# A change to a kernel

A Trainium2 kernel in Tile. Each change is traced through the code before it is run; then its result is given, and at the end why.

## The inputs

From the reference program:

~~~python
kernel_name = 'mk_xattn_seq_d4_seqx_r4_b4bd35'
~~~

The reference program's inputs, by name, type and shape:

~~~text
x: float32 [4, 512, 512]
ctx_2048: float32 [4, 512, 512]
mask_Bx1xSxS2_ff0: float32 [4, 1, 512, 512]
mask_BxS2_ik0: int32 [4, 512]
L0_xattn_Wq: float32 [512, 512]
L0_xattn_bq: float32 [512]
L0_xattn_Wk: float32 [512, 128]
L0_xattn_bk: float32 [128]
L0_xattn_Wv: float32 [512, 128]
L0_xattn_bv: float32 [128]
L0_xattn_Wo: float32 [512, 512]
L0_xattn_bo: float32 [512]
L0_xattn_gamma: float32 [512]
L0_xattn_beta: float32 [512]
L1_xattn_ln1_w: float32 [512]
L1_xattn_ln1_b: float32 [512]
L1_xattn_ln2_w: float32 [512]
L1_xattn_ln2_b: float32 [512]
L1_xattn_maa_x: float32 [512]
L1_xattn_maa_w: float32 [512]
L1_xattn_maa_k: float32 [512]
L1_xattn_maa_v: float32 [512]
L1_xattn_maa_r: float32 [512]
L1_xattn_maa_g: float32 [512]
L1_xattn_maa_w1: float32 [512, 160]
L1_xattn_maa_w2: float32 [5, 32, 512]
L1_xattn_time_decay: float32 [512]
L1_xattn_decay_w1: float32 [512, 64]
L1_xattn_decay_w2: float32 [64, 512]
L1_xattn_faaaa: float32 [32, 16, 1]
L1_xattn_Wr: float32 [512, 512]
L1_xattn_Wk: float32 [512, 512]
L1_xattn_Wv: float32 [512, 512]
L1_xattn_Wg: float32 [512, 512]
L1_xattn_Wo: float32 [512, 512]
L1_xattn_gn_w: float32 [512]
L1_xattn_gn_b: float32 [512]
L1_xattn_fmaa_k: float32 [512]
L1_xattn_fmaa_r: float32 [512]
L1_xattn_fWk: float32 [512, 512]
L1_xattn_fWr: float32 [512, 512]
L1_xattn_fWv: float32 [512, 512]
L2_xattn_ln1_w: float32 [512]
L2_xattn_ln1_b: float32 [512]
L2_xattn_ln2_w: float32 [512]
L2_xattn_ln2_b: float32 [512]
L2_xattn_maa_x: float32 [512]
L2_xattn_maa_w1: float32 [512, 160]
L2_xattn_maa_w2: float32 [5, 32, 512]
L2_xattn_maa_stack: float32 [5, 512]
L2_xattn_time_decay: float32 [512]
L2_xattn_decay_w1: float32 [512, 64]
L2_xattn_decay_w2: float32 [64, 512]
L2_xattn_faaaa: float32 [32, 16]
L2_xattn_Wr: float32 [512, 512]
L2_xattn_Wk: float32 [512, 512]
L2_xattn_Wv: float32 [512, 512]
L2_xattn_Wg: float32 [512, 512]
L2_xattn_Wo: float32 [512, 512]
L2_xattn_gn_w: float32 [512]
L2_xattn_gn_b: float32 [512]
L2_xattn_ffn_maa_k: float32 [512]
L2_xattn_ffn_maa_r: float32 [512]
L2_xattn_ffn_Wk: float32 [512, 512]
L2_xattn_ffn_Wr: float32 [512, 512]
L2_xattn_ffn_Wv: float32 [512, 512]
L3_xattn_q_w: float32 [512, 512]
L3_xattn_q_b: float32 [512]
L3_xattn_kv_w: float32 [512, 1024]
L3_xattn_kv_b: float32 [1024]
L3_xattn_out_w: float32 [512, 512]
L3_xattn_out_b: float32 [512]
L3_xattn_postnorm_w: float32 [512]
L3_xattn_mlp_w1: float32 [512, 2048]
L3_xattn_mlp_b1: float32 [2048]
L3_xattn_mlp_w2: float32 [2048, 512]
L3_xattn_mlp_b2: float32 [512]
~~~

## The kernel

This version passes the check below. Parts that the changes do not touch are left out, as marked.

~~~python
from contextlib import ExitStack
import concourse.bass as bass
import concourse.tile as tile
from concourse import mybir
from concourse._compat import with_exitstack
from concourse.masks import make_identity
F32 = mybir.dt.float32
I32 = mybir.dt.int32
AF = mybir.ActivationFunctionType
ALU = mybir.AluOpType
AX = mybir.AxisListType
PSUM = bass.MemoryType.PSUM
P = 128
B, L, C = 4, 512, 512
KC = C // P
LT = L // P
HS = 16
TS = 256
BUFS = {"mix": 4, "cx": 3}
NW = 4
NVEC = 15
(V_MAAX, V_MAA, V_DECAY, V_LN1W, V_LN1B, V_GNW, V_GNB, V_LN2W, V_LN2B, V_FK, V_FR) = (
# ... lines 23 to 25 left out
def tile_xattn_rwkv_perceiver(ctx: ExitStack, tc: tile.TileContext, t: dict, out: bass.AP):
    nc = tc.nc
    const = ctx.enter_context(tc.tile_pool(name="const", bufs=1))
    xpool = ctx.enter_context(tc.tile_pool(name="xres", bufs=1))
    wpool = ctx.enter_context(tc.tile_pool(name="w", bufs=NW))
    ident = const.tile([P, P], F32, name="ident")
    make_identity(nc, ident)
    mhalf = const.tile([P, TS // 4], F32, name="mhalf")
    nc.gpsimd.memset(mhalf, -0.5)
    def group_mask(n, name):
        g = P // n
        m = const.tile([P, n], F32, name=name)
        nc.gpsimd.memset(m, 1.0)
        nc.gpsimd.affine_select(
            out=m, in_=m, compare_op=ALU.is_ge, fill=0.0, base=0, pattern=[[-g, n]], channel_multiplier=1
        )
        nc.gpsimd.affine_select(
            out=m, in_=m, compare_op=ALU.is_ge, fill=0.0, base=g - 1, pattern=[[g, n]], channel_multiplier=-1
        )
        return m
    mask16 = group_mask(8, "mask16")
    xn = [[xpool.tile([P, C], F32, name=f"x_{b}_{lt}") for lt in range(LT)] for b in range(B)]
    def load_w(src, name):
        w = wpool.tile([P, KC, C], F32, tag="w", name=name)
        nc.sync.dma_start(w, src.rearrange("(k p) n -> p k n", p=P))
        return w
    def row_bcast(pool, src, n, name):
        r = pool.tile([P, n], F32, name=name)
        nc.sync.dma_start(r, src[None, :].to_broadcast([P, n]))
        return r
    def mm(ps, pairs):
        for i, (lhsT, rhs) in enumerate(pairs):
            nc.tensor.matmul(ps, lhsT, rhs, start=(i == 0), stop=(i == len(pairs) - 1))
    def inv_sqrt(pool, var, n, scale, eps, tag):
        r = pool.tile([P, n], F32, tag=tag, name=tag)
        nc.vector.tensor_scalar(r, var, scale, eps, ALU.mult, ALU.add)
        nc.gpsimd.tensor_tensor(r, r, mhalf[:, :n], ALU.pow)
        return r
    def layer_norm(pool, tiles, eps, dst):
        n = len(tiles)
        mv = pool.tile([P, n, 2], F32, tag="ln_mv", name="ln_mv")
        for i, x in enumerate(tiles):
            st = pool.tile([P, 6], F32, tag="ln_st", name="ln_st", bufs=2)
            nc.vector.bn_stats(st, x)
            nc.vector.bn_aggr(mv[:, i, :], st)
        rstd = inv_sqrt(pool, mv[:, :, 1], n, 1.0, eps, "ln_rs")
        for i, x in enumerate(tiles):
            nc.vector.tensor_scalar(dst[i], x, mv[:, i, 0:1], rstd[:, i : i + 1], ALU.subtract, ALU.mult)
    def layer0():
        NG, NKV, HD = 4, 8, 16
        NR = 4
        with (
            tc.tile_pool(name="l0c", bufs=1) as cp,
            tc.tile_pool(name="l0b", bufs=2) as bp,
            tc.tile_pool(name="l0s", bufs=2) as sp,
            tc.tile_pool(name="l0ps", bufs=6, space=PSUM) as ps_s,
            tc.tile_pool(name="l0pt", bufs=1, space=PSUM) as ps_t,
            tc.tile_pool(name="l0po", bufs=1, space=PSUM) as ps_o,
        ):
            wk = cp.tile([P, KC, P], F32, name="wk")
            nc.sync.dma_start(wk, t["L0_Wk"].rearrange("(k p) n -> p k n", p=P))
            bk = cp.tile([P, 1], F32, name="bk")
            nc.sync.dma_start(bk, t["L0_bk"][:, None])
            bq = cp.tile([P, NG], F32, name="bq")
            nc.sync.dma_start(bq, t["L0_bq"])
            wq = wv = wo = bv = bo = gamma = beta = None
            par = mask16.rearrange("p (r a) -> p a r", a=2)
            pm2 = cp.tile([P, 2], F32, name="pm2")
            nc.vector.tensor_reduce(pm2, par, AX.X, ALU.add)
            bkm = cp.tile([P, 2], F32, name="bkm")
            nc.vector.tensor_scalar(bkm, pm2, bk, None, ALU.mult)
            one2 = cp.tile([P, 2], F32, name="one2")
            first = ident.rearrange("p (r a c) -> p a r c", a=2, c=HD)[:, :, :, 0]
            nc.vector.tensor_reduce(one2, first, AX.X, ALU.add)
            for a in range(2):
                nc.vector.tensor_tensor(bkm[:, a : a + 1], bkm[:, a : a + 1], one2[:, 1 - a : 2 - a], ALU.add)
            nc.vector.tensor_scalar(bq, bq, 0.25, None, ALU.mult)
            mxs = cp.tile([P, 2, LT, P], F32, name="mxs")
            nc.gpsimd.memset(mxs, 0.0)
            st = {}
            def loads(b):
                nonlocal wq, wv, bv
                d = st[b] = {"q": [None] * NG, "nm": [None] * LT, "nmT": [None] * LT, "o2": None}
                cT = d["cT"] = bp.tile([P, KC, L], F32, tag="cT", name="cT", bufs=1)
                nc.sync.dma_start(cT, t["ctxT"][:, b * L : (b + 1) * L].rearrange("(k p) n -> p k n", p=P))
                yield
                if wq is None:
                    wq = load_w(t["L0_Wq"], "l0_wq")
                xT = d["xT"] = bp.tile([P, KC, L], F32, tag="xT", name="xT", bufs=1)
                nc.sync.dma_start(xT, t["xT"][:, b * L : (b + 1) * L].rearrange("(k p) n -> p k n", p=P))
                if wv is None:
                    wv = cp.tile([P, KC, P], F32, name="wv")
                    nc.sync.dma_start(wv, t["L0_Wv"].rearrange("(k p) n -> p k n", p=P))
                    bv = row_bcast(cp, t["L0_bv"], P, "bv")
                yield
            def mask(b, lt):
                nm = st[b]["nm"][lt] = bp.tile([P, L], F32, tag="nm", name="nm", bufs=5)
                nc.sync.dma_start(nm, t["mask0"][b, 0, lt * P : (lt + 1) * P, :])
            def residual(b):
                nonlocal wo, bo, gamma, beta
                if wo is None:
                    wo = load_w(t["L0_Wo"], "l0_wo")
                    bo = row_bcast(cp, t["L0_bo"], C, "bo")
                    gamma = row_bcast(cp, t["L0_gamma"], C, "gamma")
                    beta = row_bcast(cp, t["L0_beta"], C, "beta")
                for lt in range(LT):
                    nc.sync.dma_start(xn[b][lt], t["x"][b, lt * P : (lt + 1) * P, :])
            def keys(b):
                d = st[b]
                km = d["km"] = bp.tile([P, 2, L], F32, tag="km", name="km")
                pk = ps_s.tile([P, L], F32, tag="s", name="pk")
                mm(pk, [(wk[:, k, :], d["cT"][:, k, :]) for k in range(KC)])
                for a in range(2):
                    nc.scalar.activation(
                        km[:, a, :], pk, AF.Identity, bias=bkm[:, a : a + 1], scale=pm2[:, a : a + 1]
                    )
            def vals(b):
                d = st[b]
                vp = d["vp"] = bp.tile([P, LT, NKV, 2 * HD], F32, tag="vp", name="vp")
                nc.gpsimd.memset(vp, 0.0)
                nc.gpsimd.memset(vp[:, :, :, HD : HD + 1], 1.0)
                pv = ps_s.tile([P, LT, NKV, HD], F32, tag="s", name="pv")
                for s in range(LT):
                    mm(
                        pv[:, s].rearrange("p h d -> p (h d)"),
                        [(d["cT"][:, k, s * P : (s + 1) * P], wv[:, k, :]) for k in range(KC)],
                    )
                for s in range(LT):
                    nc.vector.tensor_tensor(
                        vp[:, s, :, :HD], pv[:, s], bv.rearrange("p (h d) -> p h d", d=HD), ALU.add
                    )
            def query(b, g):
                d = st[b]
                q = d["q"][g] = bp.tile([P, L], F32, tag="q", name="q", bufs=3)
                pq = ps_s.tile([P, L], F32, tag="s", name="pq")
                mm(pq, [(wq[:, k, g * P : (g + 1) * P], d["xT"][:, k, :]) for k in range(KC)])
                nc.scalar.activation(q, pq, AF.Identity, bias=bq[:, g : g + 1], scale=0.25)
            def maskT(b, s):
                d = st[b]
                pt = ps_s.tile([P, L], F32, tag="s", name="ptm")
                for lt in range(LT):
                    nc.tensor.transpose(pt[:, lt * P : (lt + 1) * P], d["nm"][lt][:, s * P : (s + 1) * P], ident)
                nmT = d["nmT"][s] = bp.tile([P, L], F32, tag="nmT", name="nmT", bufs=5)
                nc.scalar.copy(nmT, pt)
            def scores(u):
                b, g, a, lt = u
                d = st[b]
                ps = []
                for r in range(NR):
                    rs = slice(32 * r, 32 * r + 32)
                    psc = ps_s.tile([P, L], F32, tag="s", name="psc")
                    nc.tensor.matmul(
                        psc,
                        d["q"][g][rs, lt * P : (lt + 1) * P],
                        d["km"][rs, a, :],
                        start=True,
                        stop=True,
                        tile_position=(32 * r, 0),
                    )
                    ps.append(psc)
                for r in range(NR):
                    sc = sp.tile([P, L], F32, tag="sc", name="sc", bufs=2)
                    c = 32 * r + HD * (1 - a)
                    nc.vector.tensor_tensor_reduce(
                        sc, ps[r], d["nm"][lt], 1.0, -3.0e38, ALU.add, ALU.max, mxs[:, a, lt, c : c + 1]
                    )
            def lowered(u):
                b, g, a, _ = u
                d = st[b]
                pt = ps_t.tile([P, LT, P], F32, tag="t", name="pmx")
                for lt in range(LT):
                    nc.tensor.transpose(pt[:, lt, :], mxs[:, a, lt, :], ident)
                q2 = d["q2"] = sp.tile([P, L], F32, tag="q2", name="q2")
                nc.vector.tensor_tensor(q2, d["q"][g], pt.rearrange("p l q -> p (l q)"), ALU.subtract)
            def turned(u, s, aT):
                b, g, a, _ = u
                d = st[b]
                w = sp.tile([P, NR, L], F32, tag="aT", name="aT", bufs=5)
                aT.append(w)
                nmT = d["nmT"][s]
                n = 1
                for r in range(NR):
                    rs = slice(32 * r, 32 * r + 32)
                    pst = ps_s.tile([P, L], F32, tag="s", name="pst")
                    nc.tensor.matmul(
                        pst,
                        d["km"][rs, a, s * P : (s + 1) * P],
                        d["q2"][rs, :],
                        start=True,
                        stop=True,
                        tile_position=(32 * r, 0),
                    )
                    if r < n:
                        nc.vector.tensor_tensor(w[:, r, :], pst, nmT, ALU.add)
                    else:
                        nc.scalar.copy(w[:, r, :], pst)
                nc.gpsimd.tensor_tensor(
                    w[:, n:, :], w[:, n:, :], nmT[:, None, :].to_broadcast([P, NR - n, L]), ALU.add
                )
            def weights(s, aT):
                w = aT[s].rearrange("p r l -> p (r l)")
                nc.scalar.activation(w, w, AF.Exp)
            def values(u, aT, po, ss):
                b, g, a, _ = u
                for s in ss:
                    for r in range(NR):
                        nc.tensor.matmul(
                            po[32 * r : 32 * r + 32, :],
                            st[b]["vp"][:, s, 2 * r + a, :],
                            aT[s][:, r, :],
                            start=(s == 0),
                            stop=(s == LT - 1),
                            tile_position=(0, 32 * r),
                        )
            def outputs(u, po):
                b, g, a, _ = u
                d = st[b]
                o1 = sp.tile([P, L], F32, tag="o1", name="o1")
                nc.scalar.copy(o1, po)
                yield
                if d["o2"] is None:
                    d["o2"] = [
                        sp.tile([P, NR, 2, NG, HD], F32, tag="o2", name="o2", bufs=2 * LT) for _ in range(LT)
                    ]
                pn = ps_t.tile([P, LT, NR, 2 * HD], F32, tag="t", name="pn")
                for lt in range(LT):
                    nc.tensor.transpose(
                        pn[:, lt].rearrange("p r d -> p (r d)"), o1[:, lt * P : (lt + 1) * P], ident
                    )
                rs = sp.tile([P, LT, NR], F32, tag="rs", name="rs")
                nc.vector.reciprocal(rs, pn[:, :, :, HD])
                for lt in range(LT):
                    nc.vector.tensor_tensor(
                        d["o2"][lt][:, :, a, g, :],
                        pn[:, lt, :, :HD],
                        rs[:, lt, :, None].to_broadcast([P, NR, HD]),
                        ALU.mult,
                    )
            def finish(b, lt):
                o2 = st[b]["o2"][lt].rearrange("p r a g d -> p (r a g d)")
                pt = ps_t.tile([P, KC, P], F32, tag="t", name="pt2")
                for k in range(KC):
                    nc.tensor.transpose(pt[:, k, :], o2[:, k * P : (k + 1) * P], ident)
                y = sp.tile([P, KC, P], F32, tag="o1", name="o3")
                nc.scalar.copy(y, pt)
                yield
                pp = ps_s.tile([P, C], F32, tag="s", name="pp")
                mm(pp, [(y[:, k, :], wo[:, k, :]) for k in range(KC)])
                x = xn[b][lt]
                nc.gpsimd.tensor_tensor(x, x, bo, ALU.add)
                nc.vector.tensor_tensor(x, pp, x, ALU.add)
                yield
                layer_norm(sp, [x], 1e-6, [x])
                nc.gpsimd.tensor_tensor(x, x, gamma, ALU.mult)
                nc.gpsimd.tensor_tensor(x, x, beta, ALU.add)
            units = [(b, g, a, lt) for b in range(B) for g in range(NG) for a in range(2) for lt in range(LT)]
            NU = len(units) // B
            todo = {}
            def later(i, f, *args):
                todo.setdefault(i, []).append(lambda: f(*args))
            def values_of(u, aT, ss, box):
                if ss[0] == 0:
                    box.append(ps_o.tile([P, L], F32, tag="o", name="po"))
                values(u, aT, box[0], ss)
            def spread(i, gen):
                if next(gen, NU) is None:
                    later(i + 1, spread, i + 1, gen)
            for b in range(B):
                o = b * NU
                ld = loads(b)
                if b == 0:
                    for _ in ld:
                        pass
                    for lt in range(LT):
                        mask(b, lt)
                    keys(b)
                    query(b, 0)
                    vals(b)
                    for s in range(LT):
                        maskT(b, s)
                    later(0, residual, b)
                else:
                    later(o - 29, next, ld)
                    later(o - 10, next, ld)
                    later(o - 8, keys, b)
                    later(o - 6, vals, b)
                    later(o - 3, query, b, 0)
                    for s in range(LT):
                        later(o - 3 + s, mask, b, s)
                    for s in range(LT):
                        later(o + 2 + s, maskT, b, s)
                    later(o + 2, residual, b)
                for g in range(1, NG):
                    later(o + NG * 2 * g - 4, query, b, g)
                for lt in range(LT):
                    n = o + NU + 8 + 2 * lt + lt // 2
                    later(n, lambda n=n, b=b, lt=lt: spread(n, finish(b, lt)))
            for i in range(len(units) + 21):
                if i < len(units):
                    u = units[i]
                    scores(u)
                    if u[3] == LT - 1:
                        aT, box = [], []
                        later(i + 1, lowered, u)
                        for s in range(LT):
                            later(i + 2 + s, turned, u, s, aT)
                        for s in range(LT):
                            later(i + 3 + s, weights, s, aT)
                        later(i + 6, values_of, u, aT, (0, 1), box)
                        later(i + 7, values_of, u, aT, (2, 3), box)
                        later(i + 7, lambda i=i, u=u, box=box: spread(i + 7, outputs(u, box[0])))
                for f in todo.pop(i, []):
                    f()
    def recurrent():
        E = mybir.EngineType
        with tc.manual_schedule(engines={E.PE, E.DVE, E.Activation, E.Pool}):
            recurrent_layers()
    def recurrent_layers():
        NI = 4
        NT = TS // P
        units = [(li, b, hf) for li in (1, 2) for b in range(B) for hf in range(L // TS)]
        orders = {1: "wkvrg", 2: "kwvrg"}
        G = 2 * NI
        EARLY, SOON, MID, LATE = range(4)
        with (
            tc.tile_pool(name="rl", bufs=1) as lp,
            tc.tile_pool(name="rm", bufs=2) as mp,
            tc.tile_pool(name="rs", bufs=2) as sp,
            tc.tile_pool(name="rpv", bufs=1, space=PSUM) as pvr,
            tc.tile_pool(name="rpy", bufs=1, space=PSUM) as pyp,
            tc.tile_pool(name="rpp", bufs=3, space=PSUM) as pp,
        ):
            k32 = group_mask(32, "k32")
            ksel = lp.tile([P, 4, 32], F32, name="ksel")
            nc.vector.tensor_copy(ksel, k32[:, None, :].to_broadcast([P, 4, 32]))
            kself = ksel.rearrange("p a h -> p (a h)")
            g32 = lp.tile([P, 32], F32, name="g32")
            nc.vector.tensor_reduce(g32, ident.rearrange("p (a h) -> p h a", a=4), AX.X, ALU.add)
            gm32 = lp.tile([P, 32], F32, name="gm32")
            nc.vector.tensor_scalar(gm32, g32, 1.0 / HS, None, ALU.mult)
            vsel = lp.tile([P, 32, 4], F32, name="vsel")
            nc.vector.tensor_copy(vsel, g32[:, :, None].to_broadcast([P, 32, 4]))
            vself = vsel.rearrange("p h a -> p (h a)")
            gsel = lp.tile([P, 4, 32], F32, name="gsel")
            nc.vector.tensor_copy(gsel, g32[:, None, :].to_broadcast([P, 4, 32]))
            gself = gsel.rearrange("p a h -> p (a h)")
            gmean = lp.tile([P, P], F32, name="gmean")
            nc.vector.tensor_scalar(gmean, gself, 1.0 / HS, None, ALU.mult)
            W = [lp.tile([P, 8, TS + 1], F32, name=f"W{i}") for i in range(2)]
            for w_ in W:
                nc.gpsimd.memset(w_[:, :, 0:1], 0.0)
            rp = lp.tile([P, TS], F32, name="rp")
            nc.gpsimd.memset(rp, 0.0)
            stT = lp.tile([P, KC, B, 2], F32, name="stT")
            nc.sync.dma_start(stT, t["stT"].rearrange("(k p) b r -> p k b r", p=P))
            small = {}
            def load_small(li):
                n = f"L{li}_"
                d = small[li] = {}
                vec = d["vec"] = lp.tile([P, KC, NVEC], F32, tag="vec", name=n + "vec", bufs=2)
                nc.sync.dma_start(vec, t[n + "vec"].rearrange("(k p) v -> p k v", p=P))
                vk = d["vk"] = lp.tile([P, NI, NVEC], F32, tag="veck", name=n + "veck", bufs=2)
                nc.sync.dma_start(vk, t[n + "vec"].rearrange("(p i) v -> p i v", i=NI))
                u = d["u"] = lp.tile([P, NI], F32, tag="u", name=n + "u", bufs=2)
                nc.sync.dma_start(u, t[n + "u"].rearrange("h (a i) -> (h a) i", i=NI))
                vp = lp.tile([P, NI, NVEC], F32, tag="vecp", name=n + "vecp", bufs=1)
# ... lines 392 to 395 left out
                gn = d["gn"] = lp.tile([P, NI, 2], F32, tag="gnv", name=n + "gn", bufs=2)
                nc.vector.tensor_scalar(gn, vp[:, :, V_GNW : V_GNB + 1], 0.5, None, ALU.mult)
                w1 = d["w1"] = lp.tile([P, KC, 160], F32, tag="w1", name=n + "w1")
                nc.sync.dma_start(w1, t[n + "maa_w1"].rearrange("(k p) n -> p k n", p=P))
                w2 = d["w2"] = lp.tile([P, C], F32, tag="w2", name=n + "w2")
                nc.sync.dma_start(w2, t[n + "maa_w2"][0:4].rearrange("f d c -> (f d) c"))
                dw1 = d["dw1"] = lp.tile([P, KC, 64], F32, tag="dw1", name=n + "dw1")
                nc.sync.dma_start(dw1, t[n + "decay_w1"].rearrange("(k p) n -> p k n", p=P))
                dw2 = d["dw2"] = lp.tile([96, C], F32, tag="dw2", name=n + "dw2")
                nc.sync.dma_start(dw2[:64, :], t[n + "decay_w2"])
                nc.sync.dma_start(dw2[64:, :], t[n + "maa_w2"][4])
            def perm(w, i):
                return w.rearrange("p (m i) -> p i m", i=NI)[:, i]
            def flat(a):
                return a.rearrange("p a l -> p (a l)")
            def stats(tag, tiles):
                mv = sp.tile([P, NT, 2], F32, tag="mv_" + tag, name="ln_mv")
                for i, x in enumerate(tiles):
                    s6 = sp.tile([P, 6], F32, tag="ln_st", name="ln_st", bufs=4)
                    nc.vector.bn_stats(s6, x)
                    nc.vector.bn_aggr(mv[:, i, :], s6)
                nm = mv[:, :, 0]
                nc.vector.tensor_scalar(nm, nm, -1.0, None, ALU.mult)
                rstd = inv_sqrt(sp, mv[:, :, 1], NT, 1.0, 1e-5, "rs_" + tag)
                nc.gpsimd.tensor_tensor(nm, nm, rstd, ALU.mult)
                return nm, rstd
            def scaled(tag, tiles, nm, rstd):
                z = mp.tile([P, NT, C], F32, tag=tag, name="z", bufs=BUFS[tag])
                for i, x in enumerate(tiles):
                    nc.scalar.activation(
                        z[:, i], x, AF.Identity, bias=nm[:, i : i + 1], scale=rstd[:, i : i + 1]
                    )
                return z
            def turned(z, vec, xa, wi, bi):
                for k in range(0, KC, 2):
                    pt = pp.tile([P, 2, NT, P], F32, tag="p", name="ptn")
                    for a in range(2):
                        for i in range(NT):
                            nc.tensor.transpose(pt[:, a, i, :], z[:, i, (k + a) * P : (k + a + 1) * P], ident)
                    for a in range(2):
                        nc.scalar.activation(
                            xa[:, k + a, 1:],
                            pt[:, a].rearrange("p i l -> p (i l)"),
                            AF.Identity,
                            bias=vec[:, k + a, bi : bi + 1],
                            scale=vec[:, k + a, wi : wi + 1],
                        )
            st = {}
            def mixes(q):
                li, b, hf = units[q]
                n = f"L{li}_"
                if li not in small:
# ... lines 448 to 452 left out
                xa = mp.tile([P, KC, TS + 1], F32, tag="xa", name="xa", bufs=1)
                tiles = xn[b][hf * NT : (hf + 1) * NT]
                nm, rstd = stats("mix", tiles)
                yield -10, EARLY
                z = scaled("mix", tiles, nm, rstd)
                yield -9, EARLY
                turned(z, vec, xa, V_LN1W, V_LN1B)
                nc.scalar.copy(xa[:, :, 0], stT[:, :, b, 1] if hf == 0 else st[q - 1]["last"])
                last = d["last"] = sp.tile([P, KC], F32, tag="last", name="last")
# ... lines 462 to 464 left out
                sx = mp.tile([P, KC, TS], F32, tag="sx", name="sx", bufs=1)
                nc.gpsimd.tensor_tensor(sx, xa[:, :, :TS], cur, ALU.subtract)
                yield -9, LATE
                mix = mp.tile([P, KC, TS], F32, tag="mix", name="mixx", bufs=BUFS["mix"])
                for k in range(KC):
                    nc.vector.scalar_tensor_tensor(
                        mix[:, k], sx[:, k], vec[:, k, V_MAAX : V_MAAX + 1], cur[:, k], ALU.mult, ALU.add
                    )
                yield -8, EARLY
                th = sp.tile([P, 2, TS], F32, tag="th", name="th", bufs=1)
                pm = pp.tile([P, TS], F32, tag="p", name="pm")
                mm(pm, [(c["w1"][:, k, :P], mix[:, k, :]) for k in range(KC)])
                nc.scalar.activation(th[:, 0, :], pm, AF.Tanh)
                pm = pp.tile([P, TS], F32, tag="p", name="pm")
# ... lines 479 to 489 left out
                def second(pair):
                    for x in pair:
                        ms[x] = mp.tile([P, KC, TS], F32, tag="mix", name="mix_" + x, bufs=BUFS["mix"])
                    for k in range(0, KC, 2):
                        pms = {x: pp.tile([P, 2, TS], F32, tag="p", name="pmm") for x in pair}
# ... lines 495 to 512 left out
                def mixed(pair):
                    for x in pair:
                        nc.vector.tensor_tensor(ms[x], ms[x], sx, ALU.mult)
                        nc.gpsimd.tensor_tensor(ms[x], ms[x], cur, ALU.add)
                def product(x):
                    dst = d[x] = mp.tile(full, F32, tag="o_" + x, name="o_" + x)
                    wx = load_w(t[n + "W" + x], n + "w" + x)
                    for i in range(0, NI, 2):
                        pm = pp.tile([P, 2, TS], F32, tag="p", name="pm")
# ... lines 522 to 535 left out
                        if x == "g":
                            nc.scalar.activation(dst[:, i : i + 2, :], pm, AF.Tanh, scale=0.5)
                            gates.append((flat(dst[:, i : i + 2, :]), flat(pm)))
                            continue
                        nc.scalar.copy(dst[:, i : i + 2, :], pm)
# ... lines 541 to 553 left out
                pm = pp.tile([P, TS], F32, tag="p", name="pm")
                mm(pm[:64], [(c["dw1"][:, k], ms["w"][:, k, :]) for k in range(KC)])
                td = sp.tile([64, TS], F32, tag="td", name="td", bufs=1)
# ... lines 557 to 559 left out
                dst = d["w"] = mp.tile(full, F32, tag="o_w", name="o_w")
                for i in range(0, NI, 2):
                    pm = pp.tile([P, 2, TS], F32, tag="p", name="pm")
# ... lines 563 to 577 left out
                ruk = mp.tile(full, F32, tag="mix", name="ruk", bufs=BUFS["mix"])
                product("r")
                if hf == 0:
                    S = d["S"] = sp.tile([P, NI, HS], F32, tag="S", name="S")
# ... lines 582 to 588 left out
                for dst, pm in gates:
                    nc.vector.scalar_tensor_tensor(dst, dst, 1.0, pm, ALU.add, ALU.mult)
                nc.gpsimd.tensor_tensor(ruk, ruk, d["k"], ALU.mult)
                yield 0, EARLY
                pm = pp.tile([P, TS], F32, tag="p", name="al")
                mm(pm, [(kself, ruk[:, i, :]) for i in range(NI)])
                al = sp.tile([P, TS], F32, tag="al", name="al", bufs=1)
                nc.scalar.copy(al, pm)
                yield 0, LATE
                y = d["y"] = mp.tile(full, F32, tag="y", name="y")
                nc.gpsimd.tensor_tensor(y, d["v"], al[:, None, :].to_broadcast(full), ALU.mult)
            vrs = {}
            def repeated(q, e):
                vr = vrs[q, e] = pvr.tile([P, 4, 2, TS], F32, tag="vr", name="vr")
                v = st[q]["v"]
                for a in range(4):
                    rs = slice(32 * a, 32 * a + 32)
                    nc.tensor.matmul(
                        vr[:, a].rearrange("p f l -> p (f l)"),
                        vself[rs],
                        flat(v[rs, 2 * e : 2 * e + 2, :]),
                        start=True,
                        stop=True,
# ... lines 612 to 614 left out
            def begun(g):
                q, e, i = place(g)
                d = st[q]
                if units[q][2]:
                    d["S"] = st[q - 1]["S"]
                nc.scalar.activation(
                    W[g % 2][:, :, 1:], d["w"][:, i : i + 1, :].to_broadcast([P, 8, TS]), AF.Exp, scale=-1.0
                )
                kv = kvs[g] = mp.tile([P, 8, TS + 1], F32, tag="kv", name="kv")
                nc.scalar.copy(quarters(kv)[:, :, :, 0], states(q)[:, i, e])
            def place(g):
                q, j = divmod(g, G)
                return q, j // NI, j % NI
            def quarters(kv):
                return kv.rearrange("p (q f) l -> p q f l", f=2)
            def states(q):
                return st[q]["S"].rearrange("p i (q e f) -> p i e q f", e=2, f=2)
            def scan(g):
# ... lines 633 to 635 left out
                nc.vector.tensor_tensor(
                    kv[:, :, 1:],
                    vrs[q, e].rearrange("p q f l -> p (q f) l"),
                    d["k"][:, i : i + 1, :].to_broadcast(full),
                    ALU.mult,
                )
                nc.vector.tensor_tensor_scan(flat(kv), flat(W[g % 2]), flat(kv), 0.0, ALU.mult, ALU.add)
                nc.vector.tensor_tensor(
                    kv[:, :, :TS], kv[:, :, :TS], d["r"][:, i : i + 1, :].to_broadcast(full), ALU.mult
                )
            def summed(g):
                q, e, i = place(g)
                d = st[q]
                kv = kvs.pop(g)
                if units[q][2] == 0:
                    nc.scalar.copy(states(q)[:, i, e], quarters(kv)[:, :, :, TS])
                if i == 0:
                    d["py"] = pyp.tile([P, 2, TS], F32, tag="y", name="py")
# ... lines 654 to 662 left out
            def taken(g):
                q, e, i = place(g)
                ye = st[q]["y"][:, 2 * e : 2 * e + 2, :]
                nc.vector.tensor_tensor(ye, st[q]["py"], ye, ALU.add)
            def outputs(q):
                li, b, hf = units[q]
                n = f"L{li}_"
                c, d = small[li], st[q]
                y = d["y"]
                NQ = TS // 4
                full = [P, NI, TS]
                pm = pp.tile([P, TS], F32, tag="p", name="pmean")
                mm(pm, [(gmean, y[:, i, :]) for i in range(NI)])
                mean = sp.tile([P, TS], F32, tag="mean", name="mean", bufs=1)
                nc.scalar.copy(mean, pm)
                yield 9, LATE
                nc.vector.tensor_tensor(y, y, mean[:, None, :].to_broadcast(full), ALU.subtract)
                yield 10, EARLY
                sq = mp.tile(full, F32, tag="cx", name="sq", bufs=BUFS["cx"])
                nc.scalar.activation(sq, y, AF.Square)
                yield 10, SOON
                var = pp.tile([P, NQ], F32, tag="p", name="var")
# ... lines 685 to 694 left out
                yield 10, LATE
                rstd = inv_sqrt(sp, var, NQ, 1.0, 1e-5, "gn_rs")
                yield 12, LATE
                for a in range(4):
                    rs = slice(32 * a, 32 * a + 32)
                    nc.scalar.copy(rp[rs, NQ * a : NQ * a + NQ], rstd[rs])
                yield 13, EARLY
                pm = pp.tile([P, TS], F32, tag="p", name="pbc")
                mm(pm, [(gself, rp)])
                bc = sp.tile([P, TS], F32, tag="mean", name="bc", bufs=1)
                nc.scalar.copy(bc, pm)
                yield 13, LATE
                nc.vector.tensor_tensor(y, y, bc[:, None, :].to_broadcast(full), ALU.mult)
                yield 14, EARLY
                for i in range(NI):
                    nc.scalar.activation(
                        y[:, i, :], y[:, i, :], AF.Identity, bias=c["gn"][:, i, 1:2], scale=c["gn"][:, i, 0:1]
                    )
                nc.gpsimd.tensor_tensor(y, y, d["g"], ALU.mult)
                yield 15, MID
                wo = wpool.tile([P, NI, C], F32, tag="w", name=n + "wo")
# ... lines 716 to 720 left out
                for lt in range(NT):
                    pm = pp.tile([P, C], F32, tag="p", name="pm")
                    mm(pm, [(y[:, i, lt * P : (lt + 1) * P], wo[:, i, :]) for i in range(NI)])
                    pms.append(pm)
                yield 15, LATE
                for lt in range(NT):
                    x = xn[b][hf * NT + lt]
                    nc.vector.tensor_tensor(x, pms[lt], x, ALU.add)
            def channels(q):
                li, b, hf = units[q]
                n = f"L{li}_"
                vec, d = small[li]["vec"], st[q]
                xs = xn[b][hf * NT : (hf + 1) * NT]
                nm, rstd = stats("cx", xs)
                yield 21, EARLY
                z = scaled("cx", xs, nm, rstd)
                yield 22, EARLY
                xc = mp.tile([P, KC, TS + 1], F32, tag="xc", name="xc", bufs=1)
                turned(z, vec, xc, V_LN2W, V_LN2B)
                nc.scalar.copy(xc[:, :, 0], stT[:, :, b, 0] if hf == 0 else st[q - 1]["lastc"])
                last = d["lastc"] = sp.tile([P, KC], F32, tag="lastc", name="lastc")
# ... lines 742 to 744 left out
                sx = mp.tile([P, KC, TS], F32, tag="sxc", name="sxc", bufs=1)
                nc.gpsimd.tensor_tensor(sx, xc[:, :, :TS], cur, ALU.subtract)
                def shifted(name, i):
                    dst = mp.tile([P, KC, TS], F32, tag="cx", name=name, bufs=BUFS["cx"])
                    for k in range(KC):
                        nc.scalar.activation(dst[:, k], sx[:, k], AF.Copy, scale=vec[:, k, i : i + 1])
                    nc.gpsimd.tensor_tensor(dst, dst, cur, ALU.add)
                    return dst
                yield 23, EARLY
# ... lines 754 to 757 left out
                kk = mp.tile([P, KC, TS], F32, tag="cx", name="kk", bufs=BUFS["cx"])
                fk = load_w(t[n + "fWk"], n + "fk")
                for m in range(0, KC, 2):
                    pm = pp.tile([P, 2, TS], F32, tag="p", name="pm")
# ... lines 762 to 769 left out
                for lt in range(NT):
                    pr = pp.tile([P, C], F32, tag="p", name="pr")
                    mm(pr, [(xr[:, k, lt * P : (lt + 1) * P], fr[:, k, :]) for k in range(KC)])
                    prs.append(pr)
                for lt in range(NT):
                    nc.scalar.activation(rr[:, lt], prs[lt], AF.Tanh, scale=0.5)
# ... lines 776 to 778 left out
                for lt in range(NT):
                    ls = slice(lt * P, (lt + 1) * P)
                    pv = pp.tile([P, C], F32, tag="p", name="pv")
                    mm(pv, [(kk[:, k, ls], fv[:, k, :]) for k in range(KC)])
                    pvs.append(pv)
                yield 26, LATE
                for lt in range(NT):
                    nc.vector.scalar_tensor_tensor(rr[:, lt], rr[:, lt], 1.0, pvs[lt], ALU.add, ALU.mult)
                yield 27, LATE
                for lt in range(NT):
                    nc.gpsimd.tensor_tensor(xs[lt], xs[lt], rr[:, lt], ALU.add)
            steps = {}
            def follow(q, at, gen):
                g, ph = at
                steps.setdefault((G * q + g, ph), []).append((q, gen))
            for q in range(len(units)):
                follow(q, (-11, LATE), mixes(q))
                follow(q, (9, EARLY), outputs(q))
                follow(q, (19, LATE), channels(q))
            end = G * len(units)
            for g in range(-11, end + 28):
                if g == -1:
# ... lines 801 to 805 left out
                if 0 <= g < end:
                    scan(g)
                for ph in (EARLY, SOON, MID, LATE):
                    for q, gen in steps.pop((g, ph), ()):
                        at = next(gen, None)
# ... lines 811 to 816 left out
    def layer3():
        NH, HD, N = 16, 32, 2 * L
        NB = N // P
        NR = 4
        T2 = 2 * P
        with (
            tc.tile_pool(name="l3c", bufs=1) as cp,
            tc.tile_pool(name="l3b", bufs=1) as bp,
            tc.tile_pool(name="l3s", bufs=2) as sp,
            tc.tile_pool(name="l3ps", bufs=4, space=PSUM) as ps_s,
            tc.tile_pool(name="l3pt", bufs=2, space=PSUM) as ps_t,
            tc.tile_pool(name="l3po", bufs=1, space=PSUM) as ps_o,
        ):
            cols = cp.tile([P, KC, 3], F32, name="cols3")
            nc.sync.dma_start(cols, t["L3_cols"].rearrange("(k p) v -> p k v", p=P))
            nc.vector.tensor_scalar(cols[:, :, 0], cols[:, :, 0], -1.0 / HD, None, ALU.mult)
            vb = cp.tile([P, KC], F32, name="vb")
            nc.sync.dma_start(vb, t["L3_vb"].rearrange("(k p) -> p k", p=P))
            ob = row_bcast(cp, t["L3_ob"], C, "ob")
            b1 = cp.tile([P, 4 * KC], F32, name="b1")
# ... lines 837 to 839 left out
            def begin(b):
                d = st[b]
                cT = d["cT"] = bp.tile([P, KC, L], F32, tag="cT", name="cT")
                nc.sync.dma_start(cT, t["ctxT"][:, b * L : (b + 1) * L].rearrange("(k p) n -> p k n", p=P))
                mi = bp.tile([P, L], I32, tag="mi", name="mi")
                nc.sync.dma_start(mi, t["mask3"][b : b + 1, :].to_broadcast([P, L]))
                nm = d["nm"] = bp.tile([P, 2, L], F32, tag="nm", name="nm", bufs=2)
                nc.vector.tensor_scalar(nm[:, 0], mi, 0.0, 1e30, ALU.is_equal, ALU.mult)
                nc.gpsimd.memset(nm[:, 1], 0.0)
                xT = d["xT"] = bp.tile([P, KC, L], F32, tag="xT", name="xT")
                for k in range(KC):
                    pt = ps_s.tile([P, L], F32, tag="s", name="ptx")
# ... lines 852 to 856 left out
            def prep(b, m):
# ... lines 858 to 860 left out
                for x in "qkv":
                    w3[x] = bp.tile([P, KC, P], F32, tag="w3" + x, name="w3" + x, bufs=2)
                    nc.sync.dma_start(w3[x], t["L3_W" + x][:, ms].rearrange("(k p) n -> p k n", p=P))
                q = d["q", m] = bp.tile([P, L], F32, tag="q", name="q", bufs=2)
                pm = ps_s.tile([P, L], F32, tag="s", name="pq")
# ... lines 866 to 868 left out
                kT = d["k", m] = bp.tile([P, 2, L], F32, tag="kT", name="kT", bufs=2)
                v = d["v", m] = bp.tile([P, NB, P], F32, tag="v", name="v", bufs=2)
                for a, src in enumerate((d["cT"], d["xT"])):
                    pm = ps_s.tile([P, L], F32, tag="s", name="pk")
# ... lines 873 to 875 left out
                    pm = ps_s.tile([P, LT, P], F32, tag="s", name="pv")
# ... lines 877 to 880 left out
            def scores(g, a):
                b, m, lt = g
                d = st[b]
                if a == 0:
                    d["mx"] = sp.tile([P, 2, NR], F32, tag="mx", name="mx", bufs=3)
                    d["sm"] = sp.tile([P, NR], F32, tag="sm", name="sm", bufs=3)
                    d["sc"] = [sp.tile([P, 2, L], F32, tag="sc", name="sc", bufs=8) for _ in range(NR)]
                mx = d["mx"]
                ps = []
                for r in range(NR):
                    rs = slice(32 * r, 32 * r + 32)
                    psc = ps_s.tile([P, L], F32, tag="s", name="psc")
                    nc.tensor.matmul(
                        psc,
                        d["q", m][rs, lt * P : (lt + 1) * P],
                        d["k", m][rs, a, :],
                        start=True,
                        stop=True,
                        tile_position=(32 * r, 0),
                    )
                    ps.append(psc)
                for r in range(NR):
                    nc.vector.tensor_tensor_reduce(
                        d["sc"][r][:, a, :],
                        ps[r],
                        d["nm"][:, a, :],
                        1.0,
                        mx[:, 0, r : r + 1] if a else 3.0e38,
                        ALU.add,
                        ALU.min,
                        mx[:, a, r : r + 1],
                    )
            def weights(g):
                d = st[g[0]]
                mx, sm, scs = d["mx"], d["sm"], d["sc"]
                rs = sp.tile([P, NR], F32, tag="rs", name="rs", bufs=3)
                for r in range(NR):
                    sc = scs[r].rearrange("p a l -> p (a l)")
                    nc.scalar.activation(
                        sc, sc, AF.Exp, bias=mx[:, 1, r : r + 1], scale=-1.0, accum_out=sm[:, r : r + 1]
                    )
                    nc.vector.reciprocal(rs[:, r : r + 1], sm[:, r : r + 1])
                    nc.gpsimd.tensor_scalar(sc, sc, rs[:, r : r + 1], 0.0, ALU.mult, ALU.add)
                return scs
            def turned(g, scs, ss, po):
                for s in ss:
                    pt = ps_t.tile([P, NR, P], F32, tag="t", name="pt")
                    for r in range(NR):
                        nc.tensor.transpose(pt[:, r, :], scs[r][:, s // LT, s % LT * P : (s % LT + 1) * P], ident)
                    aT = sp.tile([P, NR, P], F32, tag="aT", name="aT", bufs=6)
                    if s > 4:
                        nc.vector.tensor_copy(aT, pt)
                    else:
                        nc.scalar.copy(aT, pt)
                    sums.append((g, s, aT, po))
            sums = []
            def values():
                for g, s, aT, po in sums:
                    b, m, lt = g
                    v = st[b]["v", m]
                    for r in range(NR):
                        nc.tensor.matmul(
                            po[32 * r : 32 * r + 32, :],
                            v[:, s, 32 * r : 32 * r + 32],
                            aT[:, r, :],
                            start=(s == 0),
                            stop=(s == NB - 1),
                            tile_position=(0, 32 * r),
                        )
                    if s == NB - 1:
                        attended(g, po)
                sums.clear()
            def attended(g, po):
                b, m, lt = g
                d = st[b]
                if "y" not in d:
                    d["y"] = bp.tile([P, KC, L], F32, tag="y", name="y")
                nc.scalar.activation(d["y"][:, m, lt * P : (lt + 1) * P], po, AF.Identity, bias=vb[:, m : m + 1])
            def finish(b):
# ... lines 960 to 963 left out
                for lt in range(LT):
                    pm = ps_s.tile([P, C], F32, tag="s", name="pout")
                    mm(pm, [(y[:, k, lt * P : (lt + 1) * P], wo[:, k, :]) for k in range(KC)])
                    x = xn[b][lt]
                    ao = sp.tile([P, C], F32, tag="ao", name="ao", bufs=4)
                    nc.vector.tensor_tensor(ao, pm, ob, ALU.add)
                    nc.vector.tensor_tensor(ao, ao, x, ALU.add)
                    sq = sp.tile([P, C], F32, tag="sq", name="sq", bufs=1)
                    ss = sp.tile([P, 1], F32, tag="ss", name="ss")
# ... lines 973 to 978 left out
                for h in range(L // T2):
                    nT = bp.tile([P, KC, T2], F32, tag="nT", name="nT", bufs=2)
                    for k in range(0, KC, 2):
                        pt = ps_s.tile([P, 2, 2, P], F32, tag="s", name="ptn")
# ... lines 983 to 997 left out
                for h in range(L // T2):
                    nT = nTs[h]
                    for j in range(4):
                        m1 = load_w(t["L3_W1"][:, j * C : (j + 1) * C], f"l3_m1_{j}")
                        hT = bp.tile([P, KC, T2], F32, tag="hT", name="hT", bufs=2)
                        for m in range(0, KC, 2):
                            pm = ps_s.tile([P, 2, T2], F32, tag="s", name="ph")
# ... lines 1005 to 1013 left out
                        for i in range(2):
                            lt = 2 * h + i
                            pm = ps_s.tile([P, C], F32, tag="s", name="po2")
# ... lines 1017 to 1021 left out
            def chain(*gens):
                for x in gens:
                    yield from x
            def piece(*gens):
                return any(next(x, NB) is None for x in gens)
# ... lines 1027 to 1032 left out
            for i, g in enumerate(groups + [None]):
# ... lines 1034 to 1045 left out
                if old:
                    po = ps_o.tile([P, P], F32, tag="o", name="po", bufs=2)
# ... lines 1048 to 1110 left out
def kernel(**inputs):
# ... lines 1112 to 1116 left out
    for name, a in _layout({k: np.asarray(v) for k, v in inputs.items()}).items():
        arrays[f"in_{name}"] = a
        aps[name] = nc.dram_tensor(f"in_{name}", a.shape, mybir.dt.from_np(a.dtype), kind="ExternalInput").ap()
    out = nc.dram_tensor("out", (B, L, C), F32, kind="ExternalOutput").ap()
# ... lines 1121 to 1125 left out
~~~

## The check

Each version is built for the chip and then run in the instruction-level simulator with its race detector on. The run must end, and the outputs must be finite and agree with the reference within bounds. A version can fail by a data race, a semaphore race, a deadlock, NaN or inf, wrong values, a read of memory that it has not written, or a refusal by the build. The simulator fills memory that was never written with NaN and refuses most reads of bytes that still belong to an earlier tile. Tile gives a tile its slot at its first write; tiles of one tag take their slots in the order in which the code first writes them, while other ready work may be reordered; a deadlock over slots is found when the kernel is built. The race detector takes semaphore waits and drains, with what follows from them, as order. Queue order serves between TensorE's matmuls and transposes, except in the row-tile case below; on another engine it does not order a compute instruction's write after an earlier compute instruction's read, whatever the distance. It also counts as data races, when nothing orders them, two engines on one PSUM bank and 32-partition quadrant, reads included; two matmuls from different row tiles of one tiling mode into one bank and quadrant; and two Pool instructions in which different Q7 cores both read or both write the same 16 partitions, the cores being counted from each operand's start partition. A wait on an engine's compute instruction covers its earlier compute instructions. Most reads of SBUF or PSUM bytes last written under another tensor's name are refused, padding included.

## Change 1, to the kernel above

~~~diff
--- before.py
+++ after.py
@@ -242,16 +242,17 @@
                 d = st[b]
                 o1 = sp.tile([P, L], F32, tag="o1", name="o1")
                 nc.scalar.copy(o1, po)
-                yield
+                yield 1, PIECE
+                pn = ps_t.tile([P, LT, NR, 2 * HD], F32, tag="t", name="pn")
+                for lt in range(LT):
+                    nc.tensor.transpose(
+                        pn[:, lt].rearrange("p r d -> p (r d)"), o1[:, lt * P : (lt + 1) * P], ident
+                    )
+                yield 0, LAST
                 if d["o2"] is None:
                     d["o2"] = [
                         sp.tile([P, NR, 2, NG, HD], F32, tag="o2", name="o2", bufs=2 * LT) for _ in range(LT)
                     ]
-                pn = ps_t.tile([P, LT, NR, 2 * HD], F32, tag="t", name="pn")
-                for lt in range(LT):
-                    nc.tensor.transpose(
-                        pn[:, lt].rearrange("p r d -> p (r d)"), o1[:, lt * P : (lt + 1) * P], ident
-                    )
                 rs = sp.tile([P, LT, NR], F32, tag="rs", name="rs")
                 nc.vector.reciprocal(rs, pn[:, :, :, HD])
                 for lt in range(LT):
@@ -262,34 +263,45 @@
                         ALU.mult,
                     )
             def finish(b, lt):
+                x = xn[b][lt]
+                nc.gpsimd.tensor_tensor(x, x, bo, ALU.add)
                 o2 = st[b]["o2"][lt].rearrange("p r a g d -> p (r a g d)")
                 pt = ps_t.tile([P, KC, P], F32, tag="t", name="pt2")
                 for k in range(KC):
                     nc.tensor.transpose(pt[:, k, :], o2[:, k * P : (k + 1) * P], ident)
                 y = sp.tile([P, KC, P], F32, tag="o1", name="o3")
                 nc.scalar.copy(y, pt)
-                yield
+                yield 2, PIECE
                 pp = ps_s.tile([P, C], F32, tag="s", name="pp")
                 mm(pp, [(y[:, k, :], wo[:, k, :]) for k in range(KC)])
-                x = xn[b][lt]
-                nc.gpsimd.tensor_tensor(x, x, bo, ALU.add)
+                yield 0, LAST
                 nc.vector.tensor_tensor(x, pp, x, ALU.add)
-                yield
-                layer_norm(sp, [x], 1e-6, [x])
+                yield 1, LAST
+                mv = sp.tile([P, 2], F32, tag="ln_mv", name="ln_mv")
+                s6 = sp.tile([P, 6], F32, tag="ln_st", name="ln_st")
+                nc.vector.bn_stats(s6, x)
+                nc.vector.bn_aggr(mv, s6)
+                rstd = inv_sqrt(sp, mv[:, 1:2], 1, 1.0, 1e-6, "ln_rs")
+                yield 1, LAST
+                nc.vector.tensor_scalar(x, x, mv[:, 0:1], rstd, ALU.subtract, ALU.mult)
                 nc.gpsimd.tensor_tensor(x, x, gamma, ALU.mult)
                 nc.gpsimd.tensor_tensor(x, x, beta, ALU.add)
+            EXP, PIECE, TURN, LAST = range(4)
             units = [(b, g, a, lt) for b in range(B) for g in range(NG) for a in range(2) for lt in range(LT)]
             NU = len(units) // B
             todo = {}
-            def later(i, f, *args):
-                todo.setdefault(i, []).append(lambda: f(*args))
+            def later(i, ph, f, *args):
+                todo.setdefault((i, ph), []).append(lambda: f(*args))
+            def spread(i, gen):
+                at = next(gen, None)
+                if at:
+                    later(i + at[0], at[1], spread, i + at[0], gen)
             def values_of(u, aT, ss, box):
                 if ss[0] == 0:
                     box.append(ps_o.tile([P, L], F32, tag="o", name="po"))
                 values(u, aT, box[0], ss)
-            def spread(i, gen):
-                if next(gen, NU) is None:
-                    later(i + 1, spread, i + 1, gen)
+            def outputs_of(i, u, box):
+                spread(i, outputs(u, box[0]))
             for b in range(B):
                 o = b * NU
                 ld = loads(b)
@@ -303,39 +315,37 @@
                     vals(b)
                     for s in range(LT):
                         maskT(b, s)
-                    later(0, residual, b)
                 else:
-                    later(o - 29, next, ld)
-                    later(o - 10, next, ld)
-                    later(o - 8, keys, b)
-                    later(o - 6, vals, b)
-                    later(o - 3, query, b, 0)
+                    later(o - 29, LAST, next, ld)
+                    later(o - 10, LAST, next, ld)
+                    later(o - 8, PIECE, keys, b)
+                    later(o - 6, PIECE, vals, b)
+                    later(o - 2, PIECE, query, b, 0)
                     for s in range(LT):
-                        later(o - 3 + s, mask, b, s)
-                    for s in range(LT):
-                        later(o + 2 + s, maskT, b, s)
-                    later(o + 2, residual, b)
+                        later(o - 4 + s, LAST, mask, b, s)
+                        later(o + 2 + s, PIECE, maskT, b, s)
+                later(o + 2, LAST, residual, b)
                 for g in range(1, NG):
-                    later(o + NG * 2 * g - 4, query, b, g)
+                    later(o + 8 * g - 4, PIECE, query, b, g)
                 for lt in range(LT):
-                    n = o + NU + 8 + 2 * lt + lt // 2
-                    later(n, lambda n=n, b=b, lt=lt: spread(n, finish(b, lt)))
-            for i in range(len(units) + 21):
+                    n = o + NU + (12, 14, 16, 20)[lt]
+                    later(n, PIECE, lambda n=n, b=b, lt=lt: spread(n, finish(b, lt)))
+            for i in range(len(units) + 26):
                 if i < len(units):
                     u = units[i]
                     scores(u)
                     if u[3] == LT - 1:
                         aT, box = [], []
-                        later(i + 1, lowered, u)
+                        later(i + 1, EXP, lowered, u)
                         for s in range(LT):
-                            later(i + 2 + s, turned, u, s, aT)
-                        for s in range(LT):
-                            later(i + 3 + s, weights, s, aT)
-                        later(i + 6, values_of, u, aT, (0, 1), box)
-                        later(i + 7, values_of, u, aT, (2, 3), box)
-                        later(i + 7, lambda i=i, u=u, box=box: spread(i + 7, outputs(u, box[0])))
-                for f in todo.pop(i, []):
-                    f()
+                            later(i + 2 + s, TURN, turned, u, s, aT)
+                            later(i + 3 + s, EXP, weights, s, aT)
+                        later(i + 6, PIECE, values_of, u, aT, (0, 1), box)
+                        later(i + 8, PIECE, values_of, u, aT, (2, 3), box)
+                        later(i + 9, EXP, outputs_of, i + 9, u, box)
+                for ph in (EXP, PIECE, TURN, LAST):
+                    for f in todo.pop((i, ph), []):
+                        f()
     def recurrent():
         E = mybir.EngineType
         with tc.manual_schedule(engines={E.PE, E.DVE, E.Activation, E.Pool}):
~~~

### Trace

1. Hunks in order.
   - `outputs`: yields become tuples. The `pn` transposes (tag "t", one PSUM slot) move ahead of the `o2` allocation and into their own stage.
   - `finish`: the Pool add of `bo` moves first. Four stages follow. `layer_norm` is inlined with `ln_mv`, now [P, 2], and `ln_st`, which takes the pool's two buffers.
   - Scheduler: phases `EXP, PIECE, TURN, LAST`; `todo` is keyed by (i, ph); `spread` follows the yielded offset; `outputs_of` is new.
   - Per-batch schedule: `residual`, `query(b, 0)`, `mask` and `finish` shift in time.
   - Per-head schedule: `lowered` i+1 EXP, `turned` i+2+s TURN, `weights` i+3+s EXP, values i+6 and i+8 PIECE, outputs i+9 EXP. The loop runs to `len(units) + 26`.

2. `outputs`. For a head ending at unit i, the `o1` copy is at i+9 EXP, the `pn` transposes are at i+10 PIECE and the reads of `pn` at i+10 LAST. Does another user of tag "t" fall between? i is 3 mod 4, so `pn` stands at 1 mod 4, `pmx` at 0 mod 4, and `pt2` at offsets 12, 14, 16, 20, all even. None intervenes. `po` (one slot) is written at i+6 and i+8 and copied at i+9 EXP; the next `po` starts at i+10 PIECE. Closed.

3. `finish` data. `rstd` is [P, 1] from `mv[:, 1:2]`, and `mhalf[:, :1]` matches. The last head of a batch ends at o+31, so its `o2` writes come at o+41 LAST; the first `finish` is at o+44. `residual` ran at o+2. The operands of the Pool add, `x` and `bo`, are both in SBUF and already written. `mv` is written at n+3 and read at n+4, with two slots. Closed.

4. Tag "o1", two slots, shared by `o1` and `o3`. Around o+NU the allocations are `o1`(12), `o3`(12), `o3`(14), `o1`(16), `o3`(16). The last needs the slot of `o3`(14), whose reader, the `pp` matmul, also sits at 16 PIECE. `finish(b, 2)` was registered in advance, so it is emitted before that matmul. Is that a cycle? The matmul needs `y` from 14, `wo` and a slot of tag "s"; none of these depends on the copy into the new `o3`. That matmul is on TensorE and may be issued ahead of the blocked copy on ScalarE, so no cycle is shown.

5. `spread` and list handling. `yield 0, LAST` is reached from PIECE, so it appends to a list not yet popped. `(0, LAST)` is a non-empty tuple, hence true. Nothing appends to the list being iterated. The last `finish` starts at 128+20 and ends at 152; the range reaches 153. `PIECE` and `LAST` are bound before any generator runs. Closed.

6. Masks and loads. `mask(b, s)` is at o-4+s LAST with five `nm` slots: s=1 at o-3 reuses the old `nm[0]`, last read by `scores` at o-4; s=3 at o-1 reuses the old `nm[2]`, last read at o-2. `maskT` at o+2+s PIECE: s=1 at o+3 reuses the old `nmT[0]`, last read at o+1 TURN; s=3 at o+5 reuses the old `nmT[2]`, last read at o+3. The first new `turned` is at o+5 TURN. `xT` is reloaded at o-10, after the previous batch's last query at o-12, and `query(b, 0)` at o-2 precedes `scores` at o. Closed.

7. `aT`, five slots. The next head's s=0 at i+6 TURN takes the fifth slot. s=1 at i+7 needs the old s=0, read at i+6 PIECE. s=3 at i+9 needs the old s=2, read at i+8 PIECE. `weights` s=3 at i+6 EXP precedes the values at i+8. Closed.

8. `q2`. `lowered` does `q2 = d["q2"] = sp.tile(...)`, and `turned` reads `d["q2"][rs, :]` through the dictionary when it is called. Does each `turned` still find its own head's tile? First head of batch 0, i=3: `lowered` at 4 EXP; `turned` s=0,1,2,3 at 5, 6, 7, 8 TURN. Second head, i=7: `lowered` at 8 EXP. Both are for b=0, so `st[b]` is the same dictionary.

9. At iteration 8 the loop `for ph in (EXP, PIECE, TURN, LAST)` runs the second head's `lowered` first, replacing `d["q2"]`. Then TURN runs `turned(u, 3, aT)` of the first head, which picks up the second head's `q2`. In the version before, `todo[8]` held `turned` s=3, appended at iteration 3, ahead of `lowered`, appended at iteration 7. There the old tile was used. The phases reverse this order.

10. Middle trip, i=11 (g=1, a=0): `lowered` of i=15 and `turned` s=3 of i=11 meet at 16, with the same outcome. For i=7 (g=0, a=1), iteration 12 supplies the `q2` of g=1, so even the query is of another group. Last head of a batch, i=31: `turned` s=3 is at 36, and `lowered` of i=35 writes `st[1]`, another dictionary, so this head is right. Seven of eight heads per batch are wrong in key block s=3.

11. What the numbers become. For a=0, `km[:, 0]` has keys in rows 32r to 32r+15 and the constant one in row 32r+16. The a=1 `q2` has its maximum subtracted in row 32r, from `c = 32 * r + HD * (1 - a)`. So the block loses its own maximum subtraction and gains a term of maximum times a key element. The exponentials of keys 384 to 511 are then inconsistent with the other three blocks in both the sum and the values, and normalising does not cancel this.

12. Could this surface as something else first? The tile read is written at 8 EXP, before the read, under its own name, so the dependency is tracked; no race or unwritten read follows. Both `q2` slots are enough: the first tile is simply read less. With moderate scores the exponentials stay finite. Overflow would need a score above about 88, or huge mask sums in a maximum, which the printed lines do not show.

13. Remaining: tag "s" has six slots. `pp` holds one across TURN while `pst` tiles pass through the other five. `km` at o-8 and `vp` at o-6 each have two slots, and their previous-but-one users have ended. Closed.

14. Weighing: step 9 is a certain fault in the emitted program on every schedule, since the wrong tile is chosen while tracing. Nothing found stops the build or creates a race. The forecast is a finished run with finite output that disagrees with the reference; overflow into inf is the lesser possibility.

Verdict before the run: it gives wrong values (chance of passing: 3 in 100).

### Result

The version produced NaN or inf.

~~~text
NonfiniteError: dt.float32@aT_437_set:[[2048, 128], [1, 2048]]_acted has 30669 nonfinite elements, 11.699295043945313%
~~~

## Trying a fix

Step 9 found the fault: `turned` with s=3 takes the next head's `d["q2"]`. Without its own maximum subtracted, likely exponents overflow `AF.Exp`: 30669 of the 128 × 2048 elements of `aT_437_set` are nonfinite. Keying `q2` by head keeps the new phases.

~~~diff
--- before.py
+++ after.py
@@ -196,5 +196,5 @@
                 for lt in range(LT):
                     nc.tensor.transpose(pt[:, lt, :], mxs[:, a, lt, :], ident)
-                q2 = d["q2"] = sp.tile([P, L], F32, tag="q2", name="q2")
+                q2 = d["q2", g, a] = sp.tile([P, L], F32, tag="q2", name="q2")
                 nc.vector.tensor_tensor(q2, d["q"][g], pt.rearrange("p l q -> p (l q)"), ALU.subtract)
             def turned(u, s, aT):
@@ -211,5 +211,5 @@
                         pst,
                         d["km"][rs, a, s * P : (s + 1) * P],
-                        d["q2"][rs, :],
+                        d["q2", g, a][rs, :],
                         start=True,
                         stop=True,
~~~

Each `turned` now finds the tile of its own group and half. The first head's `q2` is read last at 8 TURN, while the second is written at 8 EXP into the other slot; the third comes at 12 EXP, so two slots suffice. The failing version was already built, and the order of first writes stays. The remaining risk is a fault hidden behind the stop, such as a race in the later stages of `finish`. Chance of passing: 91 in 100.

The patched version passed the check.

The run confirms that keying `q2` by group and half removes the nonfinite values and that the stages of `finish` hide no second fault that this check finds; the patched version was not run on a chip. It does not show where the overflow got its size. The patch cures the fault, adds no order and gives up no part of the change. No other printed place needs the same mending.

## Why change 1 failed

The rule is the code's own: a dictionary entry is read at call time, and dependencies follow the tile named. Before the change, one list per iteration kept the order of registration, so `turned` with s=3 ran ahead of the `lowered` that replaced its entry. The phases removed that protection. A chip would execute the same wrong operand (not run).

The trace in hindsight. Steps 8 to 11 found the cause; step 12 went wrong on how it shows. It said "With moderate scores the exponentials stay finite" and set overflow aside because the printed lines show no huge mask sums.

Step 11 had already established that the block loses its own maximum and gains a product with the maximum. That removes the guarantee that every exponent is at most about zero, and nothing printed replaces it. The printed code gave reason for suspicion: `nm` is added to the scores before `ALU.max`, so an additive mask can enter the maximum. If a row's maximum is hugely negative, minus that maximum times a key element can be hugely positive, depending on the key element's sign and size. The mask values are not printed, so inf should have been weighed beside wrong values rather than below them. Step 14 and the verdict carried the same misjudgement: they forecast a finished run with finite output and called overflow the lesser possibility.

The count in step 10, seven of eight heads per batch, holds. The patched version passed with only the key changed under which `q2` is stored and looked up, which agrees with the trace's finding of no second fault.

To carry over. When a change reorders deferred calls, by phases or by offsets, check every dictionary entry read at call time against each writer that can now run before the read, in the same iteration or an earlier one. If the wrong entry carries a softmax maximum, treat overflow in the exponential as a first outcome, not a remote one.
